# A change to a kernel

A Trainium2 kernel in raw Bass. Each change is traced through the code before it is run; then its result is given, and at the end why.

## The inputs

From the reference program:

~~~python
kernel_name = 'mk_gnn_resnorm_d4_gnn_r32_5cd20b'
~~~

The reference program's inputs, by name, type and shape:

~~~text
x: float32 [3125, 64]
src: int32 [103125]
dst: int32 [103125]
edge_attr_3: float32 [103125, 3]
edge_attr_32: float32 [103125, 32]
L0_gnn_W1: float32 [64, 64]
L0_gnn_a_src1: float32 [4, 16]
L0_gnn_a_dst1: float32 [4, 16]
L0_gnn_b1: float32 [64]
L0_gnn_W2: float32 [64, 64]
L0_gnn_a_src2: float32 [1, 64]
L0_gnn_a_dst2: float32 [1, 64]
L0_gnn_b2: float32 [64]
L1_gnn_q1_w: float32 [64, 64]
L1_gnn_q1_b: float32 [64]
L1_gnn_k1_w: float32 [64, 64]
L1_gnn_k1_b: float32 [64]
L1_gnn_v1_w: float32 [64, 64]
L1_gnn_v1_b: float32 [64]
L1_gnn_e1_w: float32 [32, 64]
L1_gnn_s1_w: float32 [64, 64]
L1_gnn_s1_b: float32 [64]
L1_gnn_q2_w: float32 [64, 64]
L1_gnn_q2_b: float32 [64]
L1_gnn_k2_w: float32 [64, 64]
L1_gnn_k2_b: float32 [64]
L1_gnn_v2_w: float32 [64, 64]
L1_gnn_v2_b: float32 [64]
L1_gnn_e2_w: float32 [32, 64]
L1_gnn_s2_w: float32 [64, 64]
L1_gnn_s2_b: float32 [64]
L1_gnn_skip_w: float32 [128, 64]
L1_gnn_skip_b: float32 [64]
L2_gnn_Wd1: float32 [3, 64]
L2_gnn_bd1: float32 [64]
L2_gnn_g1: float32 [64]
L2_gnn_b1: float32 [64]
L2_gnn_Wd2: float32 [64, 64]
L2_gnn_bd2: float32 [64]
L2_gnn_g2: float32 [64]
L2_gnn_b2: float32 [64]
L2_gnn_W1: float32 [64, 64]
L2_gnn_W2: float32 [64, 64]
L2_gnn_W3: float32 [64, 64]
~~~

## The kernel

This version passes the check below. Parts that the changes do not touch are left out, as marked.

~~~python
import numpy as np
import concourse.bass as bass
from concourse import mybir
from contextlib import ExitStack
N, E, D = 3125, 103125, 64
NP, NT = 125, 25
T = 128
J = 4
W = J * T
G = 102
U = 3
B = 6
assert B % U == 0 and G % B == 0
S = G * W
EP = 2 * S
TILES = EP // T
# ... lines 17 to 20 left out
MLP_IN = ["gat1", "gat2"]
KINDS = ["gat1", "gat2", "tc1", "tc2", "pt", "gc1", "gc2"]
CI, CB, CM, CN = 0, 128, 256, 320
# ... lines 24 to 36 left out
def build(nc, a):
    f32, bf16, i32 = mybir.dt.float32, mybir.dt.bfloat16, mybir.dt.int32
    ALU, ACT, AX = mybir.AluOpType, mybir.ActivationFunctionType, mybir.AxisListType.X
    ds = bass.ds
    on_axis0 = lambda ap: bass.IndirectOffsetOnAxis(ap=ap, axis=0)
    ctx = ExitStack()
    def sb(name, shape, dt=f32):
        return ctx.enter_context(nc.sbuf_tensor(name, shape, dt))
    def dram(name, shape, dt=f32):
        return nc.dram_tensor(name, shape, dt, kind="Internal").ap()
    sems = {}
    def sem(name):
        if name not in sems:
            sems[name] = ctx.enter_context(nc.semaphore(name))
        return sems[name]
    def need(eng, name, value):
        if not isinstance(value, int) or value > 0:
            eng.wait_ge(sem(name), value)
    with ctx:
# ... lines 56 to 58 left out
        flags = dram("flags", [G, 2, 2 * W], bf16)
        ends = dram("ends", [EP, 128])
        ends3 = dram("ends3", [EP, 64])
        dist = dram("dist", [G, 128, W])
        starts_d = dram("starts_d", [N + 1])
        cst = sb("cst", [128, CW])
        ident, bones = cst[:, CI:CI + 128], cst[:, CB:CB + 128]
# ... lines 66 to 68 left out
        X = sb("X", [NP, NT, D])
        H = sb("H", [NP, NT, D])
        scratch = [sb(f"scratch{i}", [128, NT, D]) for i in range(3)]
        tmp, SK = [t[0:NP] for t in scratch[0:2]], scratch[2][0:NP]
# ... lines 73 to 76 left out
        h1T = sb("h1T", [65, NT, NP])
# ... lines 78 to 81 left out
        st1 = [sb(f"st{i}", [NP, NT]) for i in range(4)]
        idx_end = sb("idx_end", [NP, NT], i32)
        idx_a = sb("idx_a", [NP, NT], i32)
        idx_b = sb("idx_b", [NP, NT], i32)
        idx_t = sb("idx_t", [NP, NT], i32)
        midd = sb("midd", [64, 2], i32)
        cross = sb("cross", [64, 1])
        crossb = sb("crossb", [64, 1])
        wc = {"gat1": sb("wc_gat1", [65, 192]), "gat2": sb("wc_gat2", [65, 192]),
              "tc1": sb("wc_tc1", [65, 256]), "tc2": sb("wc_tc2", [65, 256]), "pt": sb("wc_pt", [65, 192])}
        wT = sb("wT", [64, 2, 64])
        avec = sb("avec", [64, 4])
        amat = sb("amat", [64, 2, 192])
        skw = sb("skw", [65, 2, 64])
        we = [sb(f"we{i}", [64, 128]) for i in range(2)]
# ... lines 97 to 103 stand in the diff
        ix = [sb(f"ix{i}", [128, 2 * J], i32) for i in range(U)]
        xd = [sb(f"xd{i}", [128, J, 2, 64]) for i in range(U)]
        fl = [sb(f"fl{i}", [128, 2 * W], bf16) for i in range(U)]
        ea = [sb(f"ea{i}", [128, W]) for i in range(U)]
        ex = [sb(f"ex{i}", [128, W]) for i in range(U)]
        sr = sb("sr", [128, W])
        sl = sb("sl", [128, W])
        M = [sb(f"M{i}", [128, W + 1]) for i in range(U)]
        arg = sb("arg", [128, 2 * W])
        ap = sb("ap", [128, 2 * W])
        pv = sb("pv", [128, W])
        num = [sb(f"num{i}", [128, W]) for i in range(U)]
        den = [sb(f"den{i}", [128, W]) for i in range(U)]
        O = [sb(f"O{i}", [128, 2, J, 128]) for i in range(U)]
        O3 = [o[:, :, :, 0:64] for o in O]
        mg = sb("mg", [128, 3])
        mgb = sb("mgb", [64, 3])
        mw = sb("mw", [64, 6])
        parity = sb("parity", [64, 2])
        ps = [ctx.enter_context(nc.psum_tensor(f"ps{i}", [128, 512], f32)) for i in range(8)]
        pX, pS, pV, pR, pN, pD = ps[0], ps[1], ps[2:5], ps[5], ps[6], ps[7]
        flat = lambda t: t.rearrange("p t c -> p (t c)")
        bc = lambda t: t.unsqueeze(2).to_broadcast([NP, NT, 64])
        class Chain:
            def __init__(self, name):
                self.eng, self.sem, self.n = None, sem(name), 0
            def __call__(self, instruction):
                self.n += 1
                instruction.then_inc(self.sem, 1)
                self.eng.wait_ge(self.sem, self.n)
        node_chain = Chain("vector_chain")
        def dve_chain(dve):
# ... lines 136 to 250 stand in the diff
            return KINDS.index(kind)
        def base(kind):
            return G * (int(kind[-1]) - 1) if kind.startswith("gc") else G * order(kind)
        def count(kind, it, c):
# ... lines 255 to 260 stand in the diff
            return 2 if kind.startswith("gc") else 4 if kind.startswith("gat") else 5
        def loads_before(kind):
# ... lines 263 to 273 stand in the diff
        def pass_sp(sp, kind):
            gc = kind.startswith("gc")
            if not gc:
                sp.wait_ge(sem(f"{kind}_spread"), 16 * 2 * NT)
            def step(it, c, first, last):
                s = c % U
                g = B * it + c
                n = count(kind, it, c)
                if kind in MLP_IN and c % 2 == 0:
                    mlp_load(sp, kind, it, c)
                need(sp, f"{kind}_gathered{s}", 2 * J * 16 * lap(it, c))
                sp.dma_start(ix[s][:, :], a["src_g"][ds(g, 1), :, :].rearrange("a p j -> p (a j)")) \
                    .then_inc(sem(f"indices{s}"), 16)
                loaded = sem(f"loaded{s}")
                if gc:
                    need(sp, "gc_summed", n - U)
                    for h in range(2):
                        sp.dma_start(fl[s][64 * h:64 * h + 64, 0:W],
                                     flags[ds(g, 1), h, 0:W].to_broadcast([64, W])).then_inc(loaded, 16)
                    return
                need(sp, "shifted", n - U)
                need(sp, "values_turned", n - U)
                for h in range(2):
                    sp.dma_start(fl[s][64 * h:64 * h + 64, :], flags[ds(g, 1), h, :].to_broadcast([64, 2 * W])) \
                        .then_inc(loaded, 16)
                sv = spread.rearrange("(c g j p) f -> c g p j f", c=2, g=G, j=J)
                for h in range(2):
                    sp.dma_start(xd[s][:, :, h, :], sv[h, ds(g, 1)].rearrange("a p j f -> p (a j) f")) \
                        .then_inc(loaded, 16)
                if kind in ("tc1", "tc2"):
                    sp.dma_start(ea[s][0:64, :], a["ea32"][ds(g, 1), :, :].rearrange("a p j -> p (a j)")) \
                        .then_inc(loaded, 16)
# ... lines 306 to 312 stand in the diff
            def step(it, c, first, last):
                s = c % U
                pool.wait_ge(sem(f"indices{s}"), 16 * (uses(kind, it, c) + 1))
                need(pool, "gc_turned" if gc else "values_turned", count(kind, it, c) - U)
                if not isinstance(it, int):
                    pool.nop(nofuse=True)
                for h in range(2):
                    for j in range(J):
                        k = h * J + j
                        src = table3 if gc else table
                        to = Gt[s][:, j, 0, 64 * h:64 * h + 64] if gc else Gt[s][:, j, h, :]
# ... lines 324 to 330 stand in the diff
            ek = 128 if kind == "pt" else 64
            VS = 2 if gat else U
            def turn(out, s, half, signal):
                if edge is not None:
                    pe.matmul(out[:, :], edge[0:ek, :], ea[s][0:ek, :], start=True, stop=False)
                for j in range(J):
                    rows = Gt[s][:, j, :, :].rearrange("p c f -> p (c f)")[:, half:256:2]
                    cols = out[:, T * j:T * j + T]
                    if edge is None:
                        last = pe.transpose(cols, rows, ident)
                    else:
                        last = pe.matmul(cols, rows, ident, start=False, stop=(j == J - 1))
                last.then_inc(sem(signal), 1)
            def turn_targets(it, c):
                s = c % U
                n = count(kind, it, c)
                pe.wait_ge(sem(f"loaded{s}"), loads_before(kind) + 16 * nload(kind) * (lap(it, c) + 1))
                need(pe, "spread_out", n - 1)
                for j in range(J):
                    last = pe.transpose(pX[:, T * j:T * j + T],
                                        xd[s][:, j, :, :].rearrange("p c f -> p (c f)"), ident)
                last.then_inc(sem("targets_turned"), 1)
            def turn_sources(it, c):
                s = c % U
                n = count(kind, it, c)
                pe.wait_ge(sem(f"{kind}_gathered{s}"), 2 * J * 16 * (lap(it, c) + 1))
                need(pe, "combined", n - 1)
                turn(pS, s, 0, "logits_turned")
                need(pe, "weighed", n - VS)
                turn(pV[c % VS], s, 1, "values_turned")
            def score(it, c):
# ... lines 362 to 364 left out
                need(pe, "arguments", n - 1)
                pe.matmul(pR[:, :], bones8[:, :], sr[:, :], start=True, stop=True).then_inc(sem("scored"), 1)
            def turn_back(it, c):
# ... lines 368 to 370 left out
                need(pe, "evacuated", n - 1)
                for j in range(J):
                    out, part = pD[:, T * j:T * j + T], den[s][:, T * j:T * j + T]
                    if gat:
                        pe.matmul(out, part, even, start=True, stop=False)
                        pe.matmul(out, M[s][:, T * j + 1:T * j + T + 1], odd, start=False, stop=True)
                    else:
                        pe.transpose(out, part, ident)
                pe.wait_ge(sem("numerated"), n)
                for j in range(J):
                    last = pe.transpose(pN[:, T * j:T * j + T], num[s][:, T * j:T * j + T], ident)
                last.then_inc(sem("turned_back"), 1)
            def step(it, c, first, last):
                s = c % U
                if not last:
# ... lines 386 to 402 stand in the diff
        def sum_pe(pe, kind):
            def turn_back(it, c):
                s = c % U
                n = count(kind, it, c)
                pe.wait_ge(sem("gc_summed"), n)
                need(pe, "gc_evacuated", n - 1)
                for j in range(J):
                    last = pe.transpose(pN[:, T * j:T * j + T], num[s][:, T * j:T * j + T], ident)
                last.then_inc(sem("gc_back"), 1)
            def step(it, c, first, last):
                s = c % U
                n = count(kind, it, c)
                pe.wait_ge(sem(f"{kind}_gathered{s}"), 2 * J * 16 * (lap(it, c) + 1))
                need(pe, "gc_summed", n - U)
                for j in range(J):
                    turned = pe.transpose(pV[s][:, T * j:T * j + T], Gt[s][:, j, 0, :], ident)
                turned.then_inc(sem("gc_turned"), 1)
                if not first:
                    turn_back(it, c - 1)
            walk(pe, step)
            turn_back(0, G - 1)
        def merge_states(dve, kind, gc):
            chain = dve_chain(dve)
            if gc:
                dve.wait_ge(sem("gc_summed"), base(kind) + G)
                chain(dve.tensor_copy(mg[:, 1:2], num[U - 1][:, W - 1:W]))
            else:
                dve.wait_ge(sem("numerated"), base(kind) + G)
                dve.wait_ge(sem("denominated"), base(kind) + G)
# ... lines 432 to 434 left out
            dve.sem_inc(sem("last"), 1)
            dve.wait_ge(sem("moved"), 16 * (order(kind) + 1))
# ... lines 437 to 439 left out
            else:
# ... lines 441 to 445 left out
                dve.wait_ge(sem("merge_exp"), order(kind) + 1)
# ... lines 447 to 452 left out
                if kind.startswith("gat"):
# ... lines 454 to 457 left out
        def sum_dve(dve, kind):
            def step(it, c, first, last):
# ... lines 460 to 463 left out
                need(dve, "gc_back", n - U)
                need(dve, "gc_summed", n - 1)
                dve.tensor_tensor_scan(num[s][:, :], fl[s][:, 0:W], pV[s][:, :], num[s - 1][:, W - 1:W],
                                       ALU.mult, ALU.add).then_inc(sem("gc_summed"), 1)
            walk(dve, step)
            merge_states(dve, kind, True)
        def pass_dve(dve, kind):
            tc, gat = kind in ("tc1", "tc2"), kind.startswith("gat")
            tc_base = base(kind) - base("tc1")
            logit = pR if tc else sl if gat else sr
# ... lines 474 to 480 left out
            def step(it, c, first, last):
# ... lines 482 to 488 left out
                if not last:
                    spread_targets(it, c + 1)
                if gat:
# ... lines 492 to 494 left out
                if not first:
                    weigh(it, c - 1)
                if gat:
                    need(dve, "turned_back", n - U)
                dve.tensor_copy(M[s][:, 0:1], M[s - 1][:, W:W + 1]).then_inc(sem("max_carried"), 1)
                if tc:
                    dve.wait_ge(sem("scored"), n - base("tc1"))
                elif gat:
                    dve.wait_ge(sem("logits"), n)
                else:
                    dve.wait_ge(sem("combined"), n)
                dve.tensor_tensor_scan(M[s][:, 1:W + 1], new, logit[:, :], M[s - 1][:, W:W + 1],
                                       ALU.add, ALU.max).then_inc(sem("maxima"), 1)
                if not first:
                    sum_denominators(it, c - 1)
                dve.wait_ge(sem("max_carried"), n)
                dve.wait_ge(sem("maxima"), n)
                need(dve, "exponentiated", n - 1)
# ... lines 513 to 525 stand in the diff
                dve.wait_ge(sem("exponentiated"), n)
                dve.wait_ge(sem("values_turned"), n)
                need(dve, "numerated", n - 1)
                values = pV[c % (2 if gat else U)]
                dve.tensor_tensor(pv[:, :], ap[:, W:2 * W], values[:, :], ALU.mult) \
                    .then_inc(sem("weighed"), 1)
            def sum_denominators(it, c):
                s = c % U
                n = count(kind, it, c)
                need(dve, "turned_back", n - U)
                need(dve, "denominated", n - 1)
                dve.tensor_tensor_scan(den[s][:, :], ap[:, 0:W], ap[:, W:2 * W], den[s - 1][:, W - 1:W],
                                       ALU.mult, ALU.add).then_inc(sem("denominated"), 1)
            def sum_numerators(it, c):
                s = c % U
                dve.wait_ge(sem("weighed"), count(kind, it, c))
# ... lines 542 to 548 stand in the diff
            if gat:
                mlp_tail_dve(dve, kind)
        def pass_act(act, kind):
            gc, gat = kind.startswith("gc"), kind.startswith("gat")
            w = 64 if gc else 128
            to = (ends3 if gc else ends).rearrange("(c g j p) f -> c g p j f", c=2, g=G, j=J)
            def exponentiate(it, c):
                s = c % U
                n = count(kind, it, c)
                act.wait_ge(sem("arguments"), n)
                act.wait_ge(sem("decays"), n)
                need(act, "denominated", n - 1)
                need(act, "numerated", n - 1)
                act.activation(ap[:, :], arg[:, :], ACT.Exp).then_inc(sem("exponentiated"), 1)
            def evacuate(it, c):
                s = c % U
                n = count(kind, it, c)
                act.wait_ge(sem("gc_back" if gc else "turned_back"), n)
                need(act, f"stored{s}", 32 * uses(kind, it, c))
                o = sem("gc_evacuated" if gc else "evacuated")
                for k, bank in enumerate([pN] if gc else [pN, pD]):
                    kept = act.activation(O[s][:, :, :, 64 * k:64 * k + 64],
                                          bank[:, :].rearrange("p (j c f) -> p c j f", j=J, c=2), ACT.Copy)
                kept.then_inc(o, 1)
                act.wait_ge(o, n)
                for h in range(2):
                    act.dma_start(to[h, ds(B * it + c, 1)].rearrange("a p j f -> p (a j) f"), O[s][:, h, :, 0:w]) \
                        .then_inc(sem(f"stored{s}"), 16)
            def step(it, c, first, last):
                s = c % U
                if gc:
# ... lines 580 to 592 stand in the diff
                act.activation(mw[:, 2:4], mw[:, 2:4], ACT.Exp).then_inc(sem("merge_exp"), 1)
            if gat:
                mlp_tail_act(act, kind)
        def merge_sp(sp, kind):
            gc = kind.startswith("gc")
            sp.wait_ge(sem("last"), order(kind) + 1)
            sp.dma_start(mgb[:, :], mg[64:128, :]).then_inc(sem("moved"), 16)
            sp.wait_ge(sem("merged"), order(kind) + 1)
            for s in range(U):
                sp.wait_ge(sem(f"stored{s}"), 32 * (G // U) * (order(kind) + 1))
            if gc:
                sp.dma_start(ends3[S - 1, :].rearrange("(f a) -> f a", a=1), mw[:, 4:5]) \
                    .then_inc(sem("row_merged"), 16)
            else:
# ... lines 607 to 617 left out
        def scatter_pool(pool, kind):
            pool.wait_ge(sem("tabled"), NT * (order(kind) + 1))
# ... lines 620 to 625 left out
        def tables_sp(sp, kind):
            sp.wait_ge(sem("tabled"), NT * (order(kind) + 1))
# ... lines 628 to 632 left out
        def turns_before(kind, tag):
            done = [(k, g) for k in SOFT for g in (("x", "h2") if k == "tc2" else ("x",))]
            return len(CH) * done.index((kind, tag))
        def turn_nodes_pe(pe, kind, x, tag):
            b = turns_before(kind, tag)
            for k, (t0, m) in enumerate(CH):
                if k >= 2:
                    pe.wait_ge(sem("nodes_kept"), b + k - 1)
                for i in range(m):
                    last = pe.transpose(ps[7 * (k % 2)][0:64, NP * i:NP * i + NP], x[:, t0 + i, :], ident[0:NP, 0:NP])
                last.then_inc(sem("nodes_turned"), 1)
# ... lines 644 to 650 left out
        def tables_pe(pe, kind, x, to):
# ... lines 652 to 655 left out
            for t in range(NT):
                if t >= 2:
                    pe.wait_ge(sem("tabled"), NT * order(kind) + t - 1)
                pe.matmul(ps[5 + t % 2][0:NP, 0:w.shape[1]], to[:, t, :], w[:, :], start=True, stop=True) \
                    .then_inc(sem("multiplied"), 1)
        def tables_dve(dve, kind):
            w = wc[kind].shape[1]
            for t in range(NT):
                dve.wait_ge(sem("multiplied"), NT * order(kind) + t + 1)
# ... lines 665 to 668 left out
        def layer_norm(c, dve, kind, x):
            c(dve.tensor_reduce(st1[0][:, :], x[:, :, :], AX, ALU.add))
            c(dve.tensor_scalar(st1[0][:, :], st1[0][:, :], -1.0 / D, None, ALU.mult))
# ... lines 672 to 674 left out
            c(dve.tensor_scalar(st1[0][:, :], st1[0][:, :], 1.0 / D, EPS, ALU.mult, ALU.add))
            dve.sem_inc(sem("variances"), 1)
            dve.wait_ge(sem("deviations"), NORMS.index(kind) + 1)
            c(dve.reciprocal(st1[1][:, :], st1[1][:, :]))
            c(dve.tensor_tensor(x[:, :, :], x[:, :, :], bc(st1[1][:, :]), ALU.mult))
        def sqrt_act(act, kind, tag):
            if tag == "std":
                act.wait_ge(sem("variances"), NORMS.index(kind) + 1)
# ... lines 683 to 686 left out
        def divide(c, dve, kind, out):
            dve.wait_ge(sem("taken"), 16 * NT * (order(kind) + 1))
# ... lines 689 to 691 left out
        def add_self_loops(c, dve, kind):
# ... lines 693 to 697 left out
            dve.wait_ge(sem("taken"), 16 * NT * (order(kind) + 1))
# ... lines 699 to 701 left out
            for k in range(2):
                c(dve.tensor_tensor(pairs(SK[:, :, :])[:, :, :, k], packed[:, :, :, 1],
                                    has[:, :].unsqueeze(2).to_broadcast([NP, NT, 32]), ALU.mult))
# ... lines 705 to 710 left out
            dve.wait_ge(sem("loop_exps"), 2 * (order(kind) + 1))
# ... lines 712 to 721 left out
        def post_dve(dve, kind):
            c = dve_chain(dve)
            nxt = KINDS[KINDS.index(kind) + 1] if kind != "gc2" else "out"
            if kind == "gat1":
                add_self_loops(c, dve, kind)
                c(dve.tensor_tensor(H[:, :, :], H[:, :, :],
                                    bias[:, 0:1, :].to_broadcast([NP, NT, 64]), ALU.add))
# ... lines 729 to 734 left out
            elif kind == "gat2":
                add_self_loops(c, dve, kind)
                c(dve.tensor_tensor(H[:, :, :], H[:, :, :],
                                    bias[:, 1:2, :].to_broadcast([NP, NT, 64]), ALU.add))
# ... lines 739 to 764 left out
            else:
                dve.wait_ge(sem("taken"), 16 * NT * (order(kind) + 1))
# ... lines 767 to 777 left out
        def post_act(act, kind):
            if kind.startswith("gat"):
                act.wait_ge(sem("loop_args"), order(kind) + 1)
                for t in (tmp[0], SK):
                    act.activation(t[:, :, :], t[:, :, :], ACT.Exp).then_inc(sem("loop_exps"), 1)
            if kind == "gat1":
                act.wait_ge(sem("elu_arg"), 1)
                act.activation(tmp[1][:, :, :], tmp[0][:, :, :], ACT.Exp).then_inc(sem("elu_exp"), 1)
# ... lines 786 to 791 left out
        def post_pe(pe, kind):
# ... lines 793 to 797 left out
            for t in range(NT):
# ... lines 799 to 801 left out
                pe.matmul(out, h1T[0:64, t, :], skw[0:64, 0, :], start=True, stop=False)
                pe.matmul(out, xT[:, t, :], skw[:, 1, :], start=False, stop=True).then_inc(sem("skipped"), 1)
        node_in = {"gat1": (X, xT), "gat2": (H, xT), "tc1": (X, xT), "tc2": (H, h1T), "pt": (X, xT)}
        DI = TT[:, :, :].rearrange("p t c -> p (t c)").bitcast(i32)
        cur, prv = DI[0:G, 0:2 * W], DI[0:G, 2 * W:4 * W]
# ... lines 807 to 811 left out
        fbuf = O[0][0:G, :, :, :].rearrange("p c j f -> p (c j f)").bitcast(bf16)
        def setup_sp(sp):
# ... lines 814 to 823 left out
            load(heads_i, a["heads"].unsqueeze(0).to_broadcast([NP, TILES]))
            load(midd[:, :], a["mid"].unsqueeze(0).to_broadcast([64, 2]))
# ... lines 826 to 829 left out
            row = lambda v: v.rearrange("(a f) -> a f", a=1)
            for k, v in enumerate(["L0_gnn_a_src1", "L0_gnn_a_dst1", "L0_gnn_a_src2", "L0_gnn_a_dst2"]):
                load(avec[:, k:k + 1], col(a[v].rearrange("h c -> (h c)")))
            for k in (1, 2):
                w = wc[f"tc{k}"]
                for i, q in enumerate("kvqs"):
                    load(w[0:64, 64 * i:64 * i + 64], a[f"L1_gnn_{q}{k}_w"][:, :])
                    load(w[64:65, 64 * i:64 * i + 64], row(a[f"L1_gnn_{q}{k}_b"]))
                for c in range(2):
                    load(we[k - 1][DE * c:DE * c + DE, 64 * c:64 * c + 64], a[f"L1_gnn_e{k}_w"][:, :])
                load(bias[:, k - 1, :], a[f"L0_gnn_b{k}"].unsqueeze(0).to_broadcast([NP, 64]))
            load(skw[0:64, 0, :], a["L1_gnn_skip_w"][0:64, :])
            load(skw[0:64, 1, :], a["L1_gnn_skip_w"][64:128, :])
            load(skw[64:65, 1, :], row(a["L1_gnn_skip_b"]))
            for i, q in enumerate(["W2", "W3", "W1"]):
                load(wc["pt"][0:64, 64 * i:64 * i + 64], a[f"L2_gnn_{q}"][:, :])
            for c in range(2):
                load(wd1[3 * c:3 * c + 3, 64 * c:64 * c + 64], a["L2_gnn_Wd1"][:, :])
                load(wd1[6:7, 64 * c:64 * c + 64], row(a["L2_gnn_bd1"]))
                load(wd2[64 * c:64 * c + 64, 64 * c:64 * c + 64], a["L2_gnn_Wd2"][:, :])
                for i, q in enumerate(["g1", "b1", None, "g2", "b2"]):
                    if q:
                        load(pv4[64 * c:64 * c + 64, i:i + 1], col(a[f"L2_gnn_{q}"]))
                load(bd2row[:, 64 * c:64 * c + 64], row(a["L2_gnn_bd2"]))
            assert n[0] == 16 * LOADS, n[0] // 16
# ... lines 855 to 862 left out
            sp.dma_start(starts_d[N:N + 1].unsqueeze(0), ecol[:, :]).then_inc(sem("starts_out"), 16)
# ... lines 864 to 869 left out
        ecol = sb("ecol", [1, 1])
        def setup_pool(pool):
            pool.wait_ge(sem("tile_index"), 1)
            for t in range(NT):
                pool.indirect_dma_start(out=rows_i[:, t, :], out_offset=None, in_=a["dst_rows"][:, :],
                                        in_offset=on_axis0(idx_t[:, t:t + 1])).then_inc(sem("rows_in"), 16)
        def setup_pe(pe):
            pe.wait_ge(sem("amat_made"), 1)
            for k in range(2):
                pe.matmul(ps[6][0:64, 192 * k:192 * k + 192], wT[:, k, :], amat[:, k, :], start=True, stop=True) \
                    .then_inc(sem("gat_weights"), 1)
            pe.matmul(ps[7][:, 0:1], bd2row[:, :], cst[0:1, CI:CI + 1], start=True, stop=True) \
                .then_inc(sem("bd2_turned"), 1)
        def setup_dve(dve):
# ... lines 884 to 891 stand in the diff
                dve.memset(w[64:65, :], 0.0)
            dve.memset(ecol[:, :], float(E))
            for s in (ex[U - 1], num[U - 1], den[U - 1], M[U - 1]):
                dve.memset(s[:, :], 0.0)
            dve.memset(mg[:, :], 0.0)
            dve.memset(epsc[:, :], EPS)
# ... lines 898 to 903 stand in the diff
                    block = amat[:, k, 128 * i:128 * i + 64]
                    mask = bones[0:64, 0:64] if k else hmask
                    c(dve.tensor_scalar(block, mask, avec[:, 2 * k + i:2 * k + i + 1], None, ALU.mult))
            c(dve.tensor_reduce(parity[:, 0:1], even[0:64, :], AX, ALU.add))
            c(dve.tensor_reduce(parity[:, 1:2], odd[0:64, :], AX, ALU.add))
            c(dve.tensor_scalar(bones8[:, :], bones, float(D) ** -0.5, None, ALU.mult))
            for t, p in ((wd1, 7), (wd2, 128), (bd2row, 1)):
                v = t[:, :].rearrange("p (c f) -> p c f", c=2)
                c(dve.tensor_reduce(mcol[0:p, :], v, AX, ALU.add))
                c(dve.tensor_scalar(mcol[0:p, :], mcol[0:p, :], -1.0 / D, None, ALU.mult))
                c(dve.tensor_tensor(v, v, mcol[0:p, :].unsqueeze(2).to_broadcast([p, 2, 64]), ALU.add))
            c(dve.tensor_scalar(wc["pt"][0:64, 0:64], wc["pt"][0:64, 0:64], -1.0, None, ALU.mult))
            dve.sem_inc(sem("amat_made"), 1)
            for k in range(2):
                dve.wait_ge(sem("gat_weights"), 2)
                c(dve.tensor_copy(wc[f"gat{k + 1}"][0:64, :], ps[6][0:64, 192 * k:192 * k + 192]))
            dve.wait_ge(sem("bd2_turned"), 1)
            c(dve.tensor_copy(pv4[:, 2:3], ps[7][:, 0:1]))
# ... lines 922 to 937 left out
            c(dve.tensor_tensor(R[:, :, :], R[:, :, :], nid.unsqueeze(2).to_broadcast([NP, NT, 128]), ALU.is_lt))
            c(dve.tensor_reduce(starts[:, :], R[:, :, :], AX, ALU.add))
            c(dve.scalar_tensor_tensor(starts[:, :], st1[0][:, :], float(T), starts[:, :], ALU.mult, ALU.add))
# ... lines 941 to 959 left out
            def place(out, value, keep):
# ... lines 961 to 967 left out
            place(idx_a, t1[:, :], t2[:, :])
            c(dve.tensor_scalar(t1[:, :], endsn[:, :], -1.0, float(3 * S), ALU.mult, ALU.add))
            c(dve.tensor_scalar(t2[:, :], endsn[:, :], float(S), None, ALU.is_gt))
            place(idx_b, t1[:, :], t2[:, :])
# ... lines 972 to 977 left out
        def _(sp):
            setup_sp(sp)
            for kind in KINDS:
# ... lines 981 to 986 left out
                if kind == "pt":
                    for q in range(U):
                        sp.wait_ge(sem(f"mlp_stored{q}"), 16 * (G // U))
# ... lines 990 to 995 left out
        def _(pool):
# ... lines 997 to 1005 left out
        def _(pe):
# ... lines 1007 to 1013 left out
        def _(dve):
# ... lines 1015 to 1021 left out
        def _(act):
# ... lines 1023 to 1028 left out
WEIGHTS = (["L0_gnn_" + w for w in ("a_src1", "a_dst1", "b1", "a_src2", "a_dst2", "b2")]
           + [f"L1_gnn_{w}{k}_{p}" for k in (1, 2) for w in "qkvs" for p in "wb"]
           + ["L1_gnn_e1_w", "L1_gnn_e2_w", "L1_gnn_skip_w", "L1_gnn_skip_b"]
           + ["L2_gnn_" + w for w in ("Wd1", "bd1", "g1", "b1", "Wd2", "bd2", "g2", "b2", "W1", "W2", "W3")])
def lay_out(inputs):
    f = {k: np.asarray(v) for k, v in inputs.items()}
    def streams(v, pad):
        v = np.concatenate([v, np.full((EP - E,) + v.shape[1:], pad, v.dtype)])
        return np.stack([v[:S], v[S:][::-1]])
    src = streams(f["src"], 0).reshape(2, G, J, T)
    dst = np.concatenate([f["dst"], np.full(EP - E, N, f["dst"].dtype)])
    both = streams(f["dst"], N)
    arrays = {
        "x": f["x"],
        "consts": shape_constants(),
        "src_g": np.ascontiguousarray(src.transpose(1, 3, 0, 2).reshape(G, T, 2 * J)),
        "dst_s": np.ascontiguousarray(np.concatenate([np.full((2, 1), -1, both.dtype), both], 1)),
        "dst_rows": dst.reshape(TILES, T),
        "heads": np.ascontiguousarray(dst[::T]),
        "mid": np.ascontiguousarray(dst[S - 1:S + 1]),
        "w1t": np.ascontiguousarray(f["L0_gnn_W1"].T),
        "w2t": np.ascontiguousarray(f["L0_gnn_W2"].T),
    }
    for name, key, k in (("ea32", "edge_attr_32", DE), ("ea3", "edge_attr_3", 3)):
        v = streams(f[key], 0).reshape(2, G, W, k)
        arrays[name] = np.ascontiguousarray(v.transpose(1, 0, 3, 2).reshape(G, 2 * k, W))
# ... lines 1055 to 1057 left out
def kernel(**inputs):
# ... lines 1059 to 1066 left out
    a["out"] = nc.dram_tensor("out_0", (N, D), mybir.dt.float32, kind="ExternalOutput").ap()
# ... lines 1068 to 1070 left out
~~~

## The check

Each version is built for the chip and then run in the instruction-level simulator with its race detector on. The run must end, and the outputs must be finite and agree with the reference within bounds. A version can fail by a data race, a semaphore race, a deadlock, NaN or inf, wrong values, a read of memory that it has not written, or a refusal by the build. The simulator fills memory that was never written with NaN and refuses most reads of bytes that still belong to an earlier tile. The race detector takes semaphore waits and drains, with what follows from them, as order. Queue order serves between TensorE's matmuls and transposes, except in the row-tile case below; on another engine it does not order a compute instruction's write after an earlier compute instruction's read, whatever the distance. It also counts as data races, when nothing orders them, two engines on one PSUM bank and 32-partition quadrant, reads included; two matmuls from different row tiles of one tiling mode into one bank and quadrant; and two Pool instructions in which different Q7 cores both read or both write the same 16 partitions, the cores being counted from each operand's start partition. A wait on an engine's compute instruction covers its earlier compute instructions. Most reads of SBUF or PSUM bytes last written under another tensor's name are refused, padding included.

## Change 1, to the kernel above

~~~diff
--- before.py
+++ after.py
@@ -97,7 +97,7 @@
         bias = sb("bias", [NP, 2, 64])
         wd1 = sb("wd1", [7, 128])
         wd2 = sb("wd2", [128, 128])
-        pv4 = sb("pv4", [128, 5])
+        pv4 = sb("pv4", [128, 6])
         mcol = sb("mcol", [128, 2])
         epsc = sb("epsc", [128, 1])
         Gt = [sb(f"Gt{i}", [128, J, 2, 128]) for i in range(U)]
@@ -136,115 +136,183 @@
             node_chain.eng = dve
             return node_chain
         MG = G // 2
-        LAG = 5
-        TAIL = [MG - 2, MG - 1]
-        assert G % 4 == 2 and MG % U == 0
-        mu, mvar = pR, pV[2]
-        ring = [scratch[i][:, :, :].rearrange("p t c -> p (t c)")[:, W * j:W * j + W]
-                for i in range(2) for j in range(3)]
-        msq, root = [scratch[2][:, :, :].rearrange("p t c -> p (t c)")[:, W * j:W * j + W] for j in range(2)]
-        mx = ea
-        def mlp_layer(it, c):
-            k, b = c % 2, (c - LAG * (c % 2)) // 2
-            loop = not isinstance(it, int)
-            return (k, it, b) if c >= 0 and (b >= 0 or loop) else None
-        def mlp_count(kind, it, b):
-            return MG * order(kind) + B // 2 * it + b + 1
+        LAG = 7
+        K = 2 * J
+        BATCHES = G // U + 1
+        LATE = [m for m in range(G, 2 * (MG - 1) + LAG + 1) if m % 2]
+        assert MG % U == 0 and len(LATE) == U and LAG >= 2 * U + 1
+        mu = mspread = pR
+        mv = pV[2][:, 0:U * K]
+        rootT = pV[2][0:U * K, 128:256]
+        parts = lambda t: [t[:, :, :].rearrange("p t c -> p (t c)")[:, W * j:W * j + W] for j in range(3)]
+        ring = parts(scratch[0]) + parts(scratch[1])
+        first = parts(scratch[2])
+        second = [t[:, :] for t in ea]
+        early = h1T[0:64, :, :].rearrange("p t c -> p (t c)")
+        mx = [early[0:7, W * j:W * j + W] for j in range(U)]
+        picks = early[0:U * K, U * W:U * W + 64 * U * K]
+        msq = sb("msq", [128, W])
+        root = sb("root", [128, U * K])
+        roots = sb("roots", [U * K, 128])
+        def mlp_here(it, m):
+            return not isinstance(it, int) or m in LATE or (0 <= m < G and not (m % 2 and m < LAG))
+        def mlp_before(kind, it, m):
+            m = m // 2 if m < LAG else G - U + LATE.index(m) if m in LATE else m - U
+            return G * order(kind) + B * it + m
+        def mlp_done(kind, it, m):
+            return mlp_before(kind, it, m) + 1
+        def mlp_group(it, m):
+            return (m - LAG * (m % 2)) // 2
         def mlp_lap(kind, it, b):
             return MG // U * order(kind) + it + b // U
-        def mlp_slot(k, b):
-            return (2 * b + LAG * k) % (2 * U)
-        def all_before(eng, name, kind, k, it, b):
-            other = b - (LAG + 1) // 2 if k == 0 else b + LAG // 2
-            if other >= MG:
-                other = MG - 1
-            need(eng, f"{name}{k}", mlp_count(kind, it, b - 1))
-            need(eng, f"{name}{1 - k}", mlp_count(kind, it, other))
+        def batch_before(kind, it, i):
+            return BATCHES * order(kind) + B // U * it + i
+        def batch_layers(it, i):
+            return LATE if i == BATCHES - 1 else [m for m in range(U * i, U * i + U) if mlp_here(it, m)]
+        def batch_columns(m):
+            return (BATCHES - 1, K * LATE.index(m)) if m in LATE else (m // U, K * (m % U))
         def mlp_load(sp, kind, it, c):
             b = c // 2
             q = b % U
-            need(sp, "mlp_product0", mlp_count(kind, it, b - U))
+            if b >= U or order(kind) > 0:
+                sp.wait_ge(sem("mlp_products"), mlp_done(kind, it, c - 2 * U))
             g = MG * order(kind) + B // 2 * it + b
-            sp.dma_start(mx[q][0:6, 0:W], a["ea3"][ds(g, 1), :, :].rearrange("a p j -> p (a j)")) \
+            sp.dma_start(mx[q][0:6, :], a["ea3"][ds(g, 1), :, :].rearrange("a p j -> p (a j)")) \
                 .then_inc(sem(f"mlp_in{q}"), 16)
-        def mlp_product(pe, kind, k, it, b):
-            q, n = b % U, mlp_count(kind, it, b)
-            if k == 0:
-                pe.wait_ge(sem(f"mlp_in{q}"), 16 * (mlp_lap(kind, it, b) + 1))
+        def mlp_product(pe, kind, it, m):
+            b = mlp_group(it, m)
+            if m % 2:
+                pe.wait_ge(sem("mlp_gelus"), mlp_done(kind, it, m - LAG))
+                w, x = wd2[:, :], first[b % U]
             else:
-                pe.wait_ge(sem("mlp_gelu0"), n)
-            all_before(pe, "mlp_scaled", kind, k, it, b)
-            w, x = (wd2[:, :], ring[mlp_slot(0, b)]) if k else (wd1[:, :], mx[q][0:7, 0:W])
-            pe.matmul(mu[:, :], w, x, start=True, stop=True).then_inc(sem(f"mlp_product{k}"), 1)
-        def mlp_variance(pe, kind, k, it, b):
-            pe.wait_ge(sem(f"mlp_squared{k}"), mlp_count(kind, it, b))
-            all_before(pe, "mlp_logged", kind, k, it, b)
-            pe.matmul(mvar[:, :], bones, msq, start=True, stop=True).then_inc(sem(f"mlp_variance{k}"), 1)
-        def mlp_root(act, kind, k, it, b):
-            n = mlp_count(kind, it, b)
-            act.wait_ge(sem(f"mlp_product{k}"), n)
-            all_before(act, "mlp_variance", kind, k, it, b)
-            if k:
-                act.activation(msq, mu[:, :], ACT.Square, bias=pv4[:, 2:3]).then_inc(sem("mlp_squared1"), 1)
-            else:
-                act.activation(msq, mu[:, :], ACT.Square).then_inc(sem("mlp_squared0"), 1)
-            act.wait_ge(sem(f"mlp_variance{k}"), n)
-            all_before(act, "mlp_scaled", kind, k, it, b)
-            act.activation(root, mvar[:, :], ACT.Ln, bias=epsc[:, :], scale=1.0 / D) \
-                .then_inc(sem(f"mlp_logged{k}"), 1)
-            act.wait_ge(sem(f"mlp_logged{k}"), n)
-            act.activation(root, root, ACT.Exp, scale=-0.5).then_inc(sem(f"mlp_rooted{k}"), 1)
-        def mlp_scale(dve, kind, k, it, b):
-            dve.wait_ge(sem(f"mlp_rooted{k}"), mlp_count(kind, it, b))
-            out = ring[mlp_slot(k, b)]
-            if k:
-                need(dve, f"mlp_stored{b % U}", 16 * mlp_lap(kind, it, b))
-                dve.scalar_tensor_tensor(out, mu[:, :], pv4[:, 2:3], root, ALU.add, ALU.mult) \
-                    .then_inc(sem("mlp_scaled1"), 1)
-            else:
-                need(dve, "mlp_product1", mlp_count(kind, it, b - U))
-                dve.tensor_tensor(out, mu[:, :], root, ALU.mult).then_inc(sem("mlp_scaled0"), 1)
-        def mlp_gelu(act, kind, k, it, b):
-            n = mlp_count(kind, it, b)
-            act.wait_ge(sem(f"mlp_scaled{k}"), n)
-            y = ring[mlp_slot(k, b)]
-            act.activation(y, y, ACT.Gelu, scale=pv4[:, 3 * k:3 * k + 1],
-                           bias=pv4[:, 1 + 3 * k:2 + 3 * k]).then_inc(sem(f"mlp_gelu{k}"), 1)
-        def mlp_store(act, kind, it, b):
-            act.wait_ge(sem("mlp_gelu1"), mlp_count(kind, it, b))
-            g = MG * order(kind) + B // 2 * it + b
-            act.dma_start(dist[ds(g, 1), :, :].rearrange("a p j -> p (a j)"), ring[mlp_slot(1, b)]) \
-                .then_inc(sem(f"mlp_stored{b % U}"), 16)
-        def mlp_gelus(act, kind, it, c):
-            layers = [mlp_layer(it, c - i) for i in range(U, 0, -1)]
-            for layer in layers:
-                if layer:
-                    mlp_gelu(act, kind, *layer)
-            for layer in layers:
-                if layer and layer[0]:
-                    mlp_store(act, kind, *layer[1:])
+                pe.wait_ge(sem(f"mlp_in{b % U}"), 16 * (mlp_lap(kind, it, b) + 1))
+                w, x = wd1[:, :], mx[b % U]
+            need(pe, "mlp_kept", mlp_before(kind, it, m))
+            pe.matmul(mu[:, :], w, x, start=True, stop=True).then_inc(sem("mlp_products"), 1)
+        def mlp_keep(act, kind, it, m):
+            act.wait_ge(sem("mlp_products"), mlp_done(kind, it, m))
+            u = ring[m % (2 * U)]
+            act.activation(u, mu[:, :], ACT.Identity, bias=pv4[:, 2 if m % 2 else 5:3 if m % 2 else 6]) \
+                .then_inc(sem("mlp_kept"), 1)
+            act.wait_ge(sem("mlp_kept"), mlp_done(kind, it, m))
+            need(act, "mlp_variances", mlp_before(kind, it, m))
+            act.activation(msq[:, :], u, ACT.Square).then_inc(sem("mlp_squared"), 1)
+        def mlp_variance(pe, kind, it, m):
+            i, column = batch_columns(m)
+            pe.wait_ge(sem("mlp_squared"), mlp_done(kind, it, m))
+            need(pe, "mlp_logged", batch_before(kind, it, i))
+            need(pe, "mlp_roots_kept", batch_before(kind, it, i) - (m < G and m % U == 0))
+            for j in range(J):
+                last = pe.matmul(mv[:, column + 2 * j:column + 2 * j + 2], msq[:, T * j:T * j + T],
+                                 bones[:, 0:128:64], start=True, stop=True)
+            last.then_inc(sem("mlp_variances"), 1)
+        def batch_roots(act, kind, it, i):
+            n = batch_before(kind, it, i)
+            act.wait_ge(sem("mlp_variances"), mlp_done(kind, it, batch_layers(it, i)[-1]))
+            need(act, "mlp_roots_turned", n)
+            act.activation(root[:, :], mv, ACT.Ln, bias=epsc[:, :], scale=1.0 / D).then_inc(sem("mlp_logged"), 1)
+            act.wait_ge(sem("mlp_logged"), n + 1)
+            act.activation(root[:, :], root[:, :], ACT.Exp, scale=-0.5).then_inc(sem("mlp_rooted"), 1)
+        def batch_turn(pe, kind, it, i):
+            n = batch_before(kind, it, i)
+            pe.wait_ge(sem("mlp_rooted"), n + 1)
+            need(pe, "mlp_roots_kept", n)
+            pe.transpose(rootT, root[:, :], ident).then_inc(sem("mlp_roots_turned"), 1)
+        def batch_keep(dve, kind, it, i):
+            dve.wait_ge(sem("mlp_roots_turned"), batch_before(kind, it, i) + 1)
+            need(dve, "mlp_spread", mlp_before(kind, it, batch_layers(it, i)[0]))
+            dve.tensor_copy(roots[:, :], rootT).then_inc(sem("mlp_roots_kept"), 1)
+        def mlp_spread(pe, kind, it, m, product):
+            i, row = batch_columns(m)
+            pe.wait_ge(sem("mlp_roots_kept"), batch_before(kind, it, i) + 1)
+            pe.wait_ge(sem("mlp_kept"), mlp_done(kind, it, product))
+            need(pe, "mlp_scaled", mlp_before(kind, it, m))
+            for j in range(J):
+                r = row + 2 * j
+                last = pe.matmul(mspread[:, T * j:T * j + T], picks[:, 64 * r:64 * r + 128], roots[:, :],
+                                 start=True, stop=True)
+            last.then_inc(sem("mlp_spread"), 1)
+        def mlp_scale(dve, kind, it, m):
+            u = ring[m % (2 * U)]
+            dve.wait_ge(sem("mlp_spread"), mlp_done(kind, it, m))
+            dve.tensor_tensor(u, u, mspread[:, :], ALU.mult).then_inc(sem("mlp_scaled"), 1)
+        def mlp_gelus(act, kind, it, i):
+            layers = batch_layers(it, i)
+            for m in layers:
+                b, k = mlp_group(it, m), m % 2
+                act.wait_ge(sem("mlp_scaled"), mlp_done(kind, it, m))
+                if k and (b >= U or order(kind) > 0):
+                    act.wait_ge(sem(f"mlp_stored{b % U}"), 16 * mlp_lap(kind, it, b))
+                act.activation((second if k else first)[b % U], ring[m % (2 * U)], ACT.Gelu,
+                               scale=pv4[:, 3 * k:3 * k + 1], bias=pv4[:, 1 + 3 * k:2 + 3 * k]) \
+                    .then_inc(sem("mlp_gelus"), 1)
+            for m in layers:
+                if m % 2:
+                    b = mlp_group(it, m)
+                    act.wait_ge(sem("mlp_gelus"), mlp_done(kind, it, m))
+                    act.dma_start(dist[ds(MG * order(kind) + B // 2 * it + b, 1), :, :]
+                                  .rearrange("a p j -> p (a j)"), second[b % U]) \
+                        .then_inc(sem(f"mlp_stored{b % U}"), 16)
+        def mlp_due(it, m):
+            m = m - U - 1
+            return m if mlp_here(it, m) else None
+        def mlp_step_pe(pe, kind, it, c, place):
+            if place == 1 and c > 0 and mlp_here(it, c - 1):
+                mlp_variance(pe, kind, it, c - 1)
+            if place == 1 and c % U == 1 and c > U:
+                batch_turn(pe, kind, it, c // U - 1)
+            if place == (c % U == 1) and mlp_due(it, c) is not None:
+                mlp_spread(pe, kind, it, mlp_due(it, c), last_layer(it, c - 1))
+            if place == 1 and mlp_here(it, c):
+                if mlp_due(it, c) is not None:
+                    pe.wait_ge(sem("mlp_scaled"), mlp_done(kind, it, mlp_due(it, c)))
+                mlp_product(pe, kind, it, c)
+        def last_layer(it, m):
+            while not mlp_here(it, m):
+                m -= 1
+            return m
+        def mlp_step_act(act, kind, it, c):
+            if c % U == 0 and c > U:
+                mlp_gelus(act, kind, it, c // U - 2)
+            if c % U == 0 and c > 0:
+                batch_roots(act, kind, it, c // U - 1)
+            if mlp_here(it, c):
+                mlp_keep(act, kind, it, c)
+        def mlp_step_dve(dve, kind, it, c, place):
+            if c % U == 1 and c > U and place == 1:
+                batch_keep(dve, kind, it, c // U - 1)
+            if place == (c % U == 1) and mlp_due(it, c) is not None:
+                mlp_scale(dve, kind, it, mlp_due(it, c))
         def mlp_tail_pe(pe, kind):
-            mlp_variance(pe, kind, *mlp_layer(0, G - 1))
-            for b in TAIL:
-                mlp_product(pe, kind, 1, 0, b)
-                mlp_variance(pe, kind, 1, 0, b)
+            full = G // U - 1
+            mlp_variance(pe, kind, 0, G - 1)
+            mlp_spread(pe, kind, 0, G - U - 1, G - 1)
+            batch_turn(pe, kind, 0, full)
+            for m in batch_layers(0, full):
+                mlp_spread(pe, kind, 0, m, G - 1)
+            pe.wait_ge(sem("mlp_scaled"), mlp_done(kind, 0, G - 1))
+            for m in LATE:
+                mlp_product(pe, kind, 0, m)
+                mlp_variance(pe, kind, 0, m)
+            batch_turn(pe, kind, 0, full + 1)
+            for m in LATE:
+                mlp_spread(pe, kind, 0, m, LATE[-1])
         def mlp_tail_act(act, kind):
-            left = [mlp_layer(0, c) for c in range(G - 1 - (G - 2) % U, G)]
-            for layer in left:
-                mlp_gelu(act, kind, *layer)
-            for layer in left:
-                if layer[0]:
-                    mlp_store(act, kind, *layer[1:])
-            for b in TAIL:
-                mlp_root(act, kind, 1, 0, b)
-            for b in TAIL:
-                mlp_gelu(act, kind, 1, 0, b)
-            for b in TAIL:
-                mlp_store(act, kind, 0, b)
+            full = G // U - 1
+            batch_roots(act, kind, 0, full)
+            mlp_gelus(act, kind, 0, full - 1)
+            mlp_gelus(act, kind, 0, full)
+            for m in LATE:
+                mlp_keep(act, kind, 0, m)
+            batch_roots(act, kind, 0, full + 1)
+            mlp_gelus(act, kind, 0, full + 1)
         def mlp_tail_dve(dve, kind):
-            mlp_scale(dve, kind, *mlp_layer(0, G - 1))
-            for b in TAIL:
-                mlp_scale(dve, kind, 1, 0, b)
+            full = G // U - 1
+            mlp_scale(dve, kind, 0, G - U - 1)
+            for i in (full, full + 1):
+                batch_keep(dve, kind, 0, i)
+                for m in batch_layers(0, i):
+                    mlp_scale(dve, kind, 0, m)
             for q in range(U):
                 dve.wait_ge(sem(f"mlp_stored{q}"), 16 * (MG // U) * (order(kind) + 1))
         def order(kind):
@@ -255,6 +323,8 @@
             return base(kind) + B * it + c + 1
         def lap(it, c):
             return B // U * it + c // U
+        def head(kind):
+            return 2 * B if kind in MLP_IN else B
         def rows_merged(kind):
             return sum(1 if k.startswith("gc") else 2 for k in KINDS[:order(kind) + 1])
         def nload(kind):
@@ -263,11 +333,11 @@
             return 16 * (G // U) * sum(nload(k) for k in KINDS[:order(kind)])
         def uses(kind, it, c):
             return (G // U) * order(kind) + lap(it, c)
-        def walk(eng, step):
-            for c in range(B):
+        def walk(eng, step, head=B):
+            for c in range(head):
                 step(0, c, c == 0, False)
-            with eng.Fori(0, G // B - 2) as it:
-                for c in range(B, 2 * B):
+            with eng.Fori(0, (G - B - head) // B) as it:
+                for c in range(head, head + B):
                     step(it, c, False, False)
             for c in range(G - B, G):
                 step(0, c, False, c == G - 1)
@@ -306,7 +376,7 @@
                 if kind == "pt":
                     sp.dma_start(ea[s][:, :], dist[ds(g, 1), :, :].rearrange("a p j -> p (a j)")) \
                         .then_inc(loaded, 16)
-            walk(sp, step)
+            walk(sp, step, head(kind))
         def pass_pool(pool, kind):
             gc = kind.startswith("gc")
             pool.wait_ge(sem("tables_written"), 16 * (order(kind) + 1))
@@ -324,7 +394,7 @@
                         pool.indirect_dma_start(out=to, out_offset=None, in_=src[:, :],
                                                 in_offset=on_axis0(ix[s][:, k:k + 1])) \
                             .then_inc(sem(f"{kind}_gathered{s}"), 16)
-            walk(pool, step)
+            walk(pool, step, head(kind))
         def pass_pe(pe, kind):
             gat = kind.startswith("gat")
             edge = None if gat else ident if kind == "pt" else we[int(kind == "tc2")]
@@ -386,17 +456,17 @@
                     turn_targets(it, c + 1)
                 if kind in ("tc1", "tc2"):
                     score(it, c)
-                if gat and mlp_layer(it, c - 1):
-                    mlp_variance(pe, kind, *mlp_layer(it, c - 1))
+                if gat:
+                    mlp_step_pe(pe, kind, it, c, 0)
                 if not last:
                     turn_sources(it, c + 1)
                 if not first:
                     turn_back(it, c - 1)
-                if gat and mlp_layer(it, c):
-                    mlp_product(pe, kind, *mlp_layer(it, c))
+                if gat:
+                    mlp_step_pe(pe, kind, it, c, 1)
             turn_targets(0, 0)
             turn_sources(0, 0)
-            walk(pe, step)
+            walk(pe, step, head(kind))
             turn_back(0, G - 1)
             if gat:
                 mlp_tail_pe(pe, kind)
@@ -513,13 +583,15 @@
                 dve.tensor_tensor(arg[:, W:2 * W], logit[:, :], M[s][:, 1:W + 1], ALU.subtract) \
                     .then_inc(sem("arguments"), 1)
                 dve.tensor_tensor(arg[:, 0:W], M[s][:, 0:W], new, ALU.add).then_inc(sem("shifted"), 1)
+                if gat:
+                    mlp_step_dve(dve, kind, it, c, 0)
                 if not first:
                     sum_numerators(it, c - 1)
                 dve.wait_ge(sem("shifted"), n)
                 dve.tensor_tensor(arg[:, 0:W], arg[:, 0:W], M[s][:, 1:W + 1], ALU.subtract) \
                     .then_inc(sem("decays"), 1)
-                if gat and mlp_layer(it, c - 1):
-                    mlp_scale(dve, kind, *mlp_layer(it, c - 1))
+                if gat:
+                    mlp_step_dve(dve, kind, it, c, 1)
             def weigh(it, c):
                 s = c % U
                 n = count(kind, it, c)
@@ -542,7 +614,7 @@
                 dve.tensor_tensor_scan(num[s][:, :], ap[:, 0:W], pv[:, :], num[s - 1][:, W - 1:W],
                                        ALU.mult, ALU.add).then_inc(sem("numerated"), 1)
             spread_targets(0, 0)
-            walk(dve, step)
+            walk(dve, step, head(kind))
             for part in (weigh, sum_denominators, sum_numerators):
                 part(0, G - 1)
             merge_states(dve, kind, False)
@@ -580,13 +652,11 @@
                     evacuate(it, c)
                     return
                 exponentiate(it, c)
-                if gat and c % U == 1:
-                    mlp_gelus(act, kind, it, c)
                 if not first:
                     evacuate(it, c - 1)
-                if gat and mlp_layer(it, c):
-                    mlp_root(act, kind, *mlp_layer(it, c))
-            walk(act, step)
+                if gat:
+                    mlp_step_act(act, kind, it, c)
+            walk(act, step, head(kind))
             if not gc:
                 evacuate(0, G - 1)
                 act.wait_ge(sem("merge_arg"), order(kind) + 1)
@@ -884,8 +954,10 @@
             c = dve_chain(dve)
             for t in (xT, h1T):
                 dve.memset(t[64:65, :, :], 1.0)
-            for t in mx:
-                dve.memset(t[0:32, 0:W], 1.0)
+            for x in mx:
+                dve.memset(x, 1.0)
+            dve.memset(pV[2][:, :], 0.0)
+            dve.memset(pv4[:, 5:6], 0.0)
             for t in (we[0], we[1], wd1, wd2):
                 dve.memset(t[:, :], 0.0)
             for w in (wc["gat1"], wc["gat2"], wc["pt"]):
@@ -898,6 +970,8 @@
             c(dve.memset(arg[:, :], 0.0))
             dve.sem_inc(sem("cleared"), 1)
             dve.wait_ge(sem("setup_loaded"), 16 * LOADS)
+            c(dve.tensor_copy(picks.rearrange("p (r f) -> p r f", f=64),
+                              ident[0:U * K, 0:U * K].unsqueeze(2).to_broadcast([U * K, U * K, 64])))
             for k in range(2):
                 c(dve.tensor_copy(amat[:, k, 64:128], ident[0:64, 0:64]))
                 for i in range(2):
~~~

### Trace

**Step 1. Hunks in order.**
- `pv4` grows to 6 columns.
- The MLP helpers are rewritten. `LAG = 7`, `K = 8`, `BATCHES = 35`, `LATE = [103, 105, 107]`. `mu` and `mspread` share `pR`; `mv` and `rootT` lie in `pV[2]`. `ring` is in scratch 0 and 1, `first` in scratch 2, `second` in `ea`, `mx` and `picks` in `h1T`. New tensors are `msq`, `root`, `roots`. New semaphores include `mlp_products`, `mlp_kept`, `mlp_scaled`, `mlp_gelus`; `mlp_stored{q}` stays.
- `head(kind)` is 12 for gat, and `walk` takes it; SP, Pool, PE, DVE and ACT pass it.
- The PE, DVE and ACT steps call `mlp_step_*`. The old `need(dve, f"mlp_stored{b % U}", ...)` in `mlp_scale` goes away.
- - Setup sets `mx` to 1.0, clears `pV[2]` and `pv4[:, 5:6]`, and builds `picks`.

**Step 2. Does the walk still cover 102 steps?** With head 12, the static steps are 0..11, `Fori(0, (102-6-12)//6 = 14)` covers 12..95, and the tail covers 96..101. For other kinds head 6 gives 15 trips, 6..95. All five gat engines use the same head, so the counts agree.

**Step 3. Counting.** `mlp_before` gives 0, 1, 2, 3 for m = 0, 2, 4, 6, then m-3 from 7 (7 gives 4), 98 for 101, and 99..101 for `LATE`. In the loop the smallest argument is 6, from `m - LAG` with m = 13 or `c - 2*U` with c = 12; 6//2 = 3 = 6-3, so the static branch does no harm. For gat2, `mlp_load` at c = 0 asks for 102-3+1 = 100 products; group 48's product in gat1 is number 94, so this is covered.

**Step 4. Shapes and operands.** `h1T` has 25*125 = 3125 columns. `picks` ends at 1536+64*24 = 3072. The largest slice starts at row 22: 1408+128 = 1536, inside. `picks` holds column r of the identity 64 times, so a 128-wide slice copies roots row r to partitions 0..63 and r+1 to 64..127. `mv` is 24 columns; each matmul fills two with the sums of the two 64-feature blocks, through `bones[:, 0:128:64]`. `rootT` takes 24 partitions by 128 columns. Batch 0 leaves the columns of m = 1 unwritten by matmul, and `dve.memset(pV[2][:, :], 0.0)` fills them. `pv4[:, 5:6]` is also cleared. No illegal operand appears; every PSUM write is by TensorE or an fp32 DVE memset. The space total cannot be formed from the print, and growth is about 2.7 KB a partition.

**Step 5. Is `pV[2]` touched by two engines at once?** `variance(4)` at PE step 5 waits on `mlp_logged` >= 1 and `mlp_roots_kept` >= 1, so ACT's Ln of batch 0 and DVE's `batch_keep(0)` have ended. For m%3 == 0, the variance precedes `batch_turn` of the preceding batch, hence the minus one; the Ln is awaited by `mlp_logged`, and the older keep by `mlp_roots_kept`. `batch_turn` waits on `mlp_rooted`, which follows the Ln. No overlap remains. gat uses only `pV[0]` and `pV[1]` for values since `VS = 2`.

**Step 6. `pR`.** Product c waits on `mlp_scaled` of c-4 and on `mlp_kept` of the preceding layer. The spread waits on `mlp_kept` of the last product and on the previous `mlp_scaled`. ACT's Identity and DVE's multiply are thus separated from each matmul.

**Step 7. Can the steps lock?** At c = 15, ACT's gelus need `mlp_scaled` of m = 11, made at DVE step 15 place 0, before the `decays` that ACT's `exponentiate(15)` awaits. DVE's place 0 needs the spread, which PE issues before `turn_sources(16)` and which waits for ACT `mlp_keep(14)`. At c = 16 the keep and the spread both sit at place 1, after `turn_back(15)`, whose `numerated` comes earlier in DVE step 16. The chain moves forward.

**Step 8. SBUF reuse on ACT, the ring.** `ring[m % 6]` is rewritten by `mlp_keep(m)` after gelu m-6 read it. In the steps, gelus of a batch are followed by `batch_roots`, whose `act.wait_ge(sem("mlp_logged"), n + 1)` waits on a later ACT instruction and covers the gelus; in `mlp_tail_act` the waits on `mlp_gelus` before the stores cover them. `first[b % U]` is rewritten by gelu m+6, which waits on a scale, on a spread that PE issued after product m+7. Both close.

**Step 9. SBUF reuse, `second`.** The gelu of an odd layer writes `second[b % U]`, and `act.dma_start(dist[...], second[b % U])` reads it. The only wait before the next write is

`if k and (b >= U or order(kind) > 0): act.wait_ge(sem(f"mlp_stored{b % U}"), 16 * mlp_lap(kind, it, b))`

The question is whether it is emitted inside the loop. The loop body has c = 12..17. `mlp_gelus(act, kind, it, c // U - 2)` runs at c = 12 with i = 2 (m = 6, 7, 8) and at c = 15 with i = 3 (m = 9, 10, 11). The odd layers are 7, 9, 11, with `mlp_group` = 0, 1, 2. All are below U = 3, and `order("gat1")` is 0. The condition is decided by Python when the body is built, and `it` does not enter it. So gat1's loop body has no such wait at all.

**Step 10. Run it.** it = 0, c = 12: gelu of m = 7 writes `second[0]`, and its store of group 0 starts with +16 on `mlp_stored0`. it = 1, c = 12 (global step 18): gelu of m = 13, global group 3, writes `second[0]` again. It should wait for `mlp_stored0` >= 16, which `mlp_lap` = it + 0 = 1 would have given. It waits only on `mlp_scaled`. The same holds for `second[1]` and `second[2]` at c = 15, through it = 13.

**Step 11. Does another wait cover the store?** The removed DVE wait on `mlp_stored` in `mlp_scale` has no successor in the loop. The other waits on it are at `mlp_tail_dve`, at SP before "pt", on ACT in gat2, and on ACT in gat1 in the static steps from c = 96 (m = 91, b = 42) and in `mlp_tail_act`. ACT's `need(act, f"stored{s}", ...)` waits for later DMAs issued from the same queue. The Trainium skill's DMA page states that completion is not FIFO per issuing engine, so those waits say nothing certain about the `dist` store. An ACT write therefore follows a DMA read of the same bytes with nothing ordering them.

**Step 12. Remaining places.** `ea` is handed to tc1 after `mlp_tail_dve` waits for every store. gat2 has `order` 1, so its loop does emit the wait, with 16*(17+it). `h1T`'s node use comes at tc2, after both gat passes; some of its neighbouring lines are left out.

**Step 13. Weighing.** Counts, banks, shapes and progress close. The unguarded reuse of `second` in gat1's loop recurs on every trip from it = 1. The values may well come out right in practice, since six steps lie between, but the detector goes by order. The forecast is a data race between the `dist` store's read of `ea` and the Gelu that rewrites it.

Verdict before the run: it fails with a data race (chance of passing: 8 in 100).

### Result

The version passed the check.

## Why change 1 passed

A near version failed with a data race:

~~~text
PsumBankConflict: PSUM bank conflict (core 0): PE WRITE(ps4) and the earlier DVE READ(ps4) both use PSUM bank 4, partitions 0-31, and nothing orders them: the earlier instruction is DVE instruction #275 and engine PE is only synchronized with DVE instructions through #274.
Prior Instruction I-13612 : DVE TensorCopy wait:S[mlp_spread]>=2 out=[dt.float32@roots_set:[[128, 24], [1, 128]]] in=[dt.float32@ps4_set+128:[[512, 24], [1, 128]]]  update:S[mlp_roots_kept]++1
[cut]
~~~

From that version to this one (the hunks that bear on the fault; 6 others are left out):

~~~diff
--- before.py
+++ after.py
@@ -200,7 +199,8 @@
             act.activation(msq[:, :], u, ACT.Square).then_inc(sem("mlp_squared"), 1)
         def mlp_variance(pe, kind, it, m):
-            i, column, _ = batch_columns(m)
+            i, column = batch_columns(m)
             pe.wait_ge(sem("mlp_squared"), mlp_done(kind, it, m))
-            need(pe, "mlp_logged", batch_before(kind, it, i - 1))
+            need(pe, "mlp_logged", batch_before(kind, it, i))
+            need(pe, "mlp_roots_kept", batch_before(kind, it, i) - (m < G and m % U == 0))
             for j in range(J):
                 last = pe.matmul(mv[:, column + 2 * j:column + 2 * j + 2], msq[:, T * j:T * j + T],
@@ -259,11 +258,11 @@
             return m if mlp_here(it, m) else None
         def mlp_step_pe(pe, kind, it, c, place):
-            if place == 0 and c > 0 and mlp_here(it, c - 1):
+            if place == 1 and c > 0 and mlp_here(it, c - 1):
                 mlp_variance(pe, kind, it, c - 1)
-            if place == 2 and c % U == 1 and c > U:
+            if place == 1 and c % U == 1 and c > U:
                 batch_turn(pe, kind, it, c // U - 1)
-            if place == (2 if c % U == 1 else 1) and mlp_due(it, c) is not None:
+            if place == (c % U == 1) and mlp_due(it, c) is not None:
                 mlp_spread(pe, kind, it, mlp_due(it, c), last_layer(it, c - 1))
-            if place == 2 and mlp_here(it, c):
+            if place == 1 and mlp_here(it, c):
                 if mlp_due(it, c) is not None:
                     pe.wait_ge(sem("mlp_scaled"), mlp_done(kind, it, mlp_due(it, c)))
~~~

The easiest break was bank 4, where `mv` and `rootT` share `pV[2]`. The near version's message names the DVE TensorCopy waiting for `mlp_spread` >= 2, which is `batch_keep` of batch 1 (its only layer is m = 4, and `mlp_before` gives 2). No spread follows at step 7, since `mlp_due` gives m = 3, which is not here. There PE's next write to the bank was likely the variance of m = 7 at step 8: it ran at place 0, ahead of the spread, and waited only on `mlp_squared` and `mlp_logged`, both raised by ACT and neither after that copy. Disjoint columns do not help, because the rule (checker and PSUM page) goes by bank and quadrant.

This version adds `need(pe, "mlp_roots_kept", batch_before(kind, it, i) - (m < G and m % U == 0))`. For m = 7 it requires 2, the increment of that copy. The spread of m = 4 also moved ahead of the variance and waits for the same 2.

`second` in gat1's loop holds too. The store of m = 7 goes out in step 12 and chunk 12's `O` store in step 13, both over 128 partitions on ACT's queue, so k = 16. `evacuate(15)` waits for `stored0` in step 16, before the Gelu of m = 13 in step 18. By the DMA page, a later descriptor's completion on one engine's queue means the earlier has finished reading.

On a chip. No chip run of this version is shown, and a pass in the simulator leaves that open.

The trace in hindsight. Step 11 went wrong. It says the `stored{s}` waits "say nothing certain about the `dist` store", citing that completion is not FIFO per issuing engine. That sentence's example is a later k = 1 DMA after an earlier k = 16 one. The trace did not work out k, nor separate reading from writing. Here both transfers have 128 as the slowest dimension, so both use the same 16 engines, and the hazard is only an ACT write after a DMA read. The same page says an earlier descriptor has finished reading when a later one on that queue completes. `need(act, f"stored{s}", 32 * uses(kind, it, c))` is printed and always runs between reuses: for slots 1 and 2, stored in step 15 and rewritten in step 21, `evacuate(18)` in step 19 covers them.

Steps 9 and 10 were right that no `mlp_stored` wait is emitted in the loop, but step 13 ranked that as a race. Step 5 closed the bank correctly, though without the step-7 case that lacks a spread. That the detector uses the same argument is likely; the result does not show it.

To carry over. When a buffer's own DMA wait is missing, look for a wait on a later DMA of the same queue that uses every engine of the first before calling a write after the DMA's read unordered. When one PSUM bank holds two uses, check each matmul into it against the other engine's last read, at trips where a usual step in between is skipped.
